# A change to a kernel

A Trainium2 kernel in Tile. Each change is traced through the code before it is run; then its result is given, and at the end why.

## The inputs

From the reference program:

~~~python
kernel_name = 'mk_conv_attn_hybrid_d4_conv_nhwc128_369ff0'
~~~

The reference program's inputs, by name, type and shape:

~~~text
x: float32 [4, 64, 64, 128]
L0_conv_w_in: float32 [128, 512]
L0_conv_conv_w: float32 [3, 3, 1, 256]
L0_conv_conv_b: float32 [256]
L0_conv_w_xproj: float32 [256, 40]
L0_conv_w_dt: float32 [8, 256]
L0_conv_b_dt: float32 [256]
L0_conv_A_log: float32 [256, 16]
L0_conv_D_param: float32 [256]
L0_conv_ln_w: float32 [256]
L0_conv_ln_b: float32 [256]
L0_conv_w_out: float32 [256, 128]
L1_conv_Wf: float32 [128, 128]
L1_conv_bf: float32 [128]
L1_conv_Wi: float32 [128, 128]
L1_conv_bi: float32 [128]
L1_conv_Wd: float32 [128, 128]
L1_conv_bd: float32 [128]
L1_conv_A_real: float32 [64, 7, 7]
L1_conv_A_imag: float32 [64, 7, 7]
L1_conv_B_real: float32 [64, 7, 7]
L1_conv_B_imag: float32 [64, 7, 7]
L2_attn_rotation_params: float32 [16384]
L2_attn_entangle_params: float32 [16384]
L2_attn_Wq: float32 [128, 128]
L2_attn_Wk: float32 [128, 128]
L2_attn_Wv: float32 [128, 128]
L2_ffn_gate_w: float32 [64, 128]
L2_ffn_gate_b: float32 [64]
L2_ffn_weight1: float32 [64, 129, 512]
L2_ffn_weight2: float32 [64, 513, 128]
L3_attn_w_down: float32 [16, 128]
L3_attn_b_down: float32 [16]
L3_attn_in_proj_w: float32 [48, 16]
L3_attn_in_proj_b: float32 [48]
L3_attn_out_proj_w: float32 [16, 16]
L3_attn_out_proj_b: float32 [16]
L3_attn_w_up: float32 [128, 16]
L3_attn_b_up: float32 [128]
L3_attn_gate: float32 [1]
L3_attn_ln_gamma: float32 [128]
L3_attn_ln_beta: float32 [128]
L3_ffn_router_w: float32 [128, 8]
L3_ffn_router_b: float32 [8]
L3_ffn_expert_w: float32 [8, 128, 128]
L3_ffn_expert_b: float32 [8, 128]
~~~

## The kernel

This version passes the check below. Parts that the changes do not touch are left out, as marked.

~~~python
from contextlib import ExitStack
import concourse.bass as bass
from concourse import mybir
from concourse.masks import make_identity
F32 = mybir.dt.float32
U32 = mybir.dt.uint32
AF = mybir.ActivationFunctionType
ALU = mybir.AluOpType
AX = mybir.AxisListType
PSUM = bass.MemoryType.PSUM
DRAM = bass.MemoryType.DRAM
P = 128
B = 4
HW = 64
S = HW * HW
NT = S // P
D = 128
BLK = 512
NBLK = S // BLK
DI = 256
NST = 16
RANK = 8
TC = 64
NCHUNK = S // TC
NH0 = NST // 2
QC = 4
CG = 32
PADW = HW + 2
C = 64
KS = 7
STEPS = 16
UT = 8
E2 = 64
H2 = 512
EG = 4
DK = 16
NH = 4
HD = 4
WIN = 144
STRIDE = 72
HALF = 72
NW = (S - WIN) // STRIDE + 1
COVER = (NW - 1) * STRIDE + WIN
GW = 3
E3 = 8
def tl(pool, shape, tag, dtype=F32, bufs=None):
    return pool.tile(shape, dtype, name=tag, tag=tag, bufs=bufs)
class Common:
    def __init__(self, ctx, tc, cst):
        self.tc, self.nc = tc, tc.nc
        nc = tc.nc
        pool = ctx.enter_context(tc.tile_pool(name="common", bufs=1))
        self.pool = pool
        self.ident = tl(pool, [P, P], "ident")
        make_identity(nc, self.ident)
        self.gmat = tl(pool, [P, P], "gmat")
        nc.sync.dma_start(self.gmat, cst["gmat"])
        self.ones = tl(pool, [P, P], "ones")
        nc.vector.memset(self.ones, 1.0)
        self.eps5 = tl(pool, [P, 1], "eps5")
        nc.vector.memset(self.eps5, 1e-5)
        self.tiny = tl(pool, [P, 1], "tiny")
        nc.vector.memset(self.tiny, 1e-8)
    def rsqrt(self, out, var, tmp):
        nc = self.nc
        nc.scalar.activation(tmp, var, AF.Sqrt, bias=self.eps5[:, 0:1])
        nc.vector.reciprocal(out, tmp)
    def load_transposed(self, dst, src, pool, pp, tag, cols=P):
        nc = self.nc
        rows = src.shape[0]
        w = tl(pool, [P, P], "lt_in")
        nc.sync.dma_start(w[0:rows, 0:cols], src)
        ps = tl(pp, [P, BLK], tag)
        nc.tensor.transpose(ps[0:cols, 0:rows], w[0:rows, 0:cols], self.ident[0:rows, 0:rows])
        nc.vector.tensor_copy(dst, ps[0:cols, 0:rows])
    def transpose4(self, dst, src, pp, tag, act):
        nc = self.nc
        ps = tl(pp, [P, BLK], tag)
        for i in range(4):
            nc.tensor.transpose(ps[:, i * P : (i + 1) * P], src[:, i, :], self.ident)
        if act:
            nc.scalar.copy(dst, ps)
        else:
            nc.vector.tensor_copy(dst, ps)
    def group_norm(self, xT, stats, pool, pp, tag):
# ... lines 86 to 117 left out
            )
def softplus(nc, out, x, u, w):
    nc.scalar.activation(u, u, AF.Exp, scale=-1.0)
    nc.vector.tensor_scalar(w, u, 1.0, None, ALU.add)
    nc.vector.scalar_tensor_tensor(u, w, 1.0, u, ALU.subtract, ALU.subtract)
    nc.scalar.activation(w, w, AF.Ln)
    nc.vector.scalar_tensor_tensor(out, x, 0.0, u, ALU.max, ALU.subtract)
    nc.vector.tensor_tensor(out, out, w, ALU.add)
def layer0(cm, x, W, x1, also, kept):
    tc, nc = cm.tc, cm.nc
    wl = kept.enter_context(tc.tile_pool(name="l0k", bufs=1))
    dr = kept.enter_context(tc.tile_pool(name="l0dram", bufs=2, space=DRAM))
    with ExitStack() as ctx:
        ctx.enter_context(nc.allow_non_contiguous_dma(reason="parameters laid over partitions"))
        wp = ctx.enter_context(tc.tile_pool(name="l0w", bufs=1))
        big = ctx.enter_context(tc.tile_pool(name="l0big", bufs=3))
        tmp = ctx.enter_context(tc.tile_pool(name="l0t", bufs=10))
        t4 = ctx.enter_context(tc.tile_pool(name="l0t4", bufs=4))
        yb = ctx.enter_context(tc.tile_pool(name="l0y", bufs=2))
        p2 = ctx.enter_context(tc.tile_pool(name="l0p2", bufs=2))
        db = ctx.enter_context(tc.tile_pool(name="l0db", bufs=3, space=PSUM))
        pp = ctx.enter_context(tc.tile_pool(name="l0pp", bufs=1, space=PSUM))
        w_in = tl(wp, [P, 4 * P], "w_in")
        nc.sync.dma_start(w_in, W["w_in"])
        w_xp = tl(wp, [P, 2, RANK + 2 * NST], "w_xp")
        nc.sync.dma_start(w_xp, W["w_xproj"].rearrange("(h p) o -> p h o", p=P))
        w_dt = tl(wp, [RANK, DI], "w_dt")
        nc.sync.dma_start(w_dt, W["w_dt"])
        w_out = tl(wl, [P, 2, D], "w_out")
        nc.sync.dma_start(w_out, W["w_out"].rearrange("(h p) o -> p h o", p=P))
        vec = tl(wl, [P, 5, 2], "vec")
        for i, name in enumerate(("conv_b", "b_dt", "D_param", "ln_w", "ln_b")):
            nc.sync.dma_start(vec[:, i, :], W[name].rearrange("(h p) -> p h", p=P))
        A = tl(wp, [P, 2, 2, NH0], "A")
        for p in range(2):
            nc.sync.dma_start(
                A[p * TC : (p + 1) * TC].rearrange("p h g n -> p (h g) n"),
                W["A_log"][:, p * NH0 : (p + 1) * NH0].rearrange("(g d) n -> d g n", d=TC),
            )
        nc.scalar.activation(A, A, AF.Exp)
        nc.vector.tensor_scalar(A, A, -1.0, None, ALU.mult)
        d4 = tl(wp, [P, 2], "d4")
        nc.vector.tensor_scalar(d4, vec[:, 2, :], 4.0, None, ALU.mult)
        avg = tl(wl, [P, P], "avg")
        nc.vector.memset(avg, 1.0 / DI)
        mask = tl(wp, [P, TC], "mask")
        nc.vector.tensor_copy(mask[0:TC, :], cm.ident[0:TC, 0:TC])
        nc.vector.tensor_copy(mask[TC:P, :], cm.ident[TC:P, TC:P][:, ::-1])
        flip = tl(wp, [P, P], "flip")
        nc.vector.memset(flip, 0.0)
        for p in range(2):
            half = slice(p * TC, (p + 1) * TC)
            nc.vector.tensor_copy(flip[half, half], cm.ident[half, half][:, ::-1])
        both = tl(wp, [P, TC], "both")
        nc.vector.tensor_copy(both[0:TC, :], cm.ident[0:TC, 0:TC])
        nc.vector.tensor_copy(both[TC:P, :], cm.ident[TC:P, TC:P])
        cdiag = tl(wp, [3 * CG, 8, 3, CG], "cdiag")
        three = tl(wp, [3 * CG, CG], "three")
        cw = tl(wp, [3 * CG, 3, 8], "cw")
        for dy in range(3):
            rows = slice(dy * CG, (dy + 1) * CG)
            nc.vector.tensor_copy(three[rows], cm.ident[rows, rows])
            for dx in range(3):
                nc.sync.dma_start(
                    cw[rows, dx, :], W["conv_w"][dy, dx, 0].rearrange("(g p) -> p g", p=CG)
                )
        for g in range(8):
            for dx in range(3):
                nc.scalar.activation(
                    cdiag[:, g, dx, :], three, AF.Copy, scale=cw[:, dx, g : g + 1]
                )
        dA = []
        for i in range(2):
            t = tl(wp, [P, QC, 2, NH0, TC], f"dA{i}")
            for c in range(QC):
                nc.vector.memset(t[:, c, :, :, 0:1], 0.0)
            dA.append(t)
        yp = tl(pp, [P, 2, 2, TC], "yp")
        BT = tl(wp, [P, NCHUNK, NST], "BT")
        xc_d = tl(dr, [8, CG, PADW * PADW + 2], "xc_d", bufs=1)
        padded = []
        for i in range(2):
            t = tl(wp, [P, 8, PADW], f"padded{i}")
            nc.vector.memset(t, 0.0)
            padded.append(t)
        for h in range(2):
            frame = xc_d[4 * h : 4 * h + 4].rearrange("g p s -> (g p) s")
            line = padded[h].rearrange("p r w -> p (r w)")
            nc.sync.dma_start(frame[:, 0:PADW], line[:, 0:PADW])
            nc.sync.dma_start(frame[:, (PADW - 1) * PADW :], line[:, 0 : PADW + 2])
        dg_d = tl(dr, [NCHUNK, P, NST * TC], "dg_d", bufs=1)
        img = {}
        def begin(b):
            img[b] = {
                "zs": tl(dr, [P, 2, S], "zs"),
                "dl": tl(dr, [2, P, S], "dl_d"),
                "ct": tl(dr, [NCHUNK, NST, TC], "ct_d"),
                "xT": tl(dr, [2, S, P], "xT_d"),
                "dT": tl(dr, [2, NCHUNK, 2, TC, P], "dT_d"),
                "y0": tl(dr, [P, 2, S], "y0_d"),
                "yr": tl(dr, [P, 2, S], "yr_d"),
            }
        def tokens(b, k, pool=tmp):
            xb = tl(pool, [P, 4, D], "t2k")
            nc.sync.dma_start(
                xb, x[b, k * BLK : (k + 1) * BLK, :].rearrange("(t p) c -> p t c", p=P)
            )
            return xb
        def turned(ps, src):
            for i in range(4):
                nc.tensor.transpose(ps[:, i * P : (i + 1) * P], src[:, i, :], cm.ident)
        def front(b, bank):
            begin(b)
            stats = tl(p2, [P, NBLK, 6], "gn_st", bufs=1)
            xb = tokens(b, 0)
            for k in range(NBLK):
                ps = bank()
                turned(ps, xb)
                nc.vector.bn_stats(stats[:, k, :], ps)
                xb = tokens(b, (k + 1) % NBLK)
                yield
            mv = tl(p2, [P, 2], "gn_mv", bufs=1)
            nc.vector.bn_aggr(mv, stats)
            yield
            pm = bank()
            nc.tensor.matmul(pm[:, 0:1], lhsT=cm.gmat, rhs=mv[:, 0:1], start=True, stop=True)
            gm = tl(p2, [P, 4], "gn_s", bufs=1)
            nc.vector.tensor_copy(gm[:, 0:1], pm[:, 0:1])
            dv = tl(p2, [P, 2], "gn_d", bufs=1)
            nc.vector.tensor_tensor(dv[:, 0:1], mv[:, 0:1], gm[:, 0:1], ALU.subtract)
            nc.vector.scalar_tensor_tensor(
                dv[:, 1:2], dv[:, 0:1], dv[:, 0:1], mv[:, 1:2], ALU.mult, ALU.add
            )
            yield
            pv = bank()
            nc.tensor.matmul(pv[:, 0:1], lhsT=cm.gmat, rhs=dv[:, 1:2], start=True, stop=True)
# ... lines 254 to 259 left out
            for k in range(NBLK):
                cols = slice(k * BLK, (k + 1) * BLK)
                ps = bank()
                turned(ps, xb)
# ... lines 264 to 270 left out
                for i in (2, 3, 0, 1):
# ... lines 272 to 275 left out
                    if i > 1:
                        t = tl(tmp, [P, BLK], "t2k")
                        nc.scalar.activation(t, ps, AF.Silu)
                        nc.sync.dma_start(img[b]["zs"][:, i - 2, cols], t)
                    else:
                        nc.scalar.copy(
                            padded[i][:, :, 1 : HW + 1], ps.rearrange("p (r w) -> p r w", w=HW)
# ... lines 283 to 289 left out
        def shifted(i, pool, tag):
            k, h = divmod(i, 2)
            x3 = [tl(pool, [3 * CG, 2, 8 * PADW], tag) for _ in range(2)]
            for dy in range(3):
                s0 = (8 * k + dy) * PADW
                for i in range(2):
                    nc.sync.dma_start(
                        x3[i][dy * CG : (dy + 1) * CG],
                        xc_d[4 * h + 2 * i : 4 * h + 2 * i + 2, :, s0 : s0 + 8 * PADW]
                        .rearrange("g p s -> p g s"),
                    )
            return x3
        def middle(b, bank, pool, tag, ahead):
            ready = [shifted(i, pool, tag) for i in range(ahead)]
            for k in range(NBLK):
                cols = slice(k * BLK, (k + 1) * BLK)
                xa = []
                for h in range(2):
# ... lines 308 to 328 left out
                    for i in range(4):
                        nc.tensor.transpose(
                            ps[:, i * P : (i + 1) * P], xa[h][:, i * P : (i + 1) * P], cm.ident
                        )
                    t = tl(tmp, [P, 4, P], "t2k")
# ... lines 334 to 338 left out
                ps = bank()
                n = RANK + 2 * NST
                for h in range(2):
                    nc.tensor.matmul(
# ... lines 343 to 350 left out
                nc.sync.dma_start(
                    img[b]["ct"][8 * k : 8 * k + 8].rearrange("c n t -> n c t"),
                    xd[RANK + NST : n, :].rearrange("n (c t) -> n c t", t=TC),
                )
                yield
                ps = bank()
                pb = ps[:, 0 : 8 * NST].rearrange("p (c n) -> p c n", n=NST)
                for c in range(8):
                    for j in range(2):
                        nc.tensor.matmul(
                            pb[j * TC : (j + 1) * TC, c, :],
                            lhsT=xr[0:n, c, :] if j else xd[0:n, c * TC : (c + 1) * TC],
                            rhs=cm.ident[0:n, RANK : RANK + NST], start=True, stop=True,
                        )
                nc.vector.tensor_copy(BT[:, 8 * k : 8 * k + 8, :], pb)
# ... lines 366 to 391 left out
                for h in range(2):
                    t = None
                    for j in range(2):
                        ps = bank()
                        if j == 0:
                            for i in range(4):
                                nc.tensor.transpose(
                                    ps[:, i * P : (i + 1) * P], rs[h][:, i * P : (i + 1) * P],
                                    cm.ident,
                                )
                        else:
                            nc.tensor.matmul(
                                ps, lhsT=flip, rhs=t.rearrange("p t c -> p (t c)"),
# ... lines 405 to 414 left out
        def back(b, bank, tmp=tmp, t4=t4):
            def fetched(k, *names):
                ts = [tl(t4, [P, 2, BLK], "t4k") for _ in names]
                for t, name in zip(ts, names):
                    nc.sync.dma_start(t, img[b][name][:, :, k * BLK : (k + 1) * BLK])
                return ts
            (y0,) = fetched(0, "y0")
            yield
            for k in range(NBLK):
                cols = slice(k * BLK, (k + 1) * BLK)
                xr = tokens(b, k, tmp)
                y, zl = fetched(k, "yr", "zs")
# ... lines 427 to 475 left out
        def place(I):
            u, c = divmod(I, NCHUNK)
            return divmod(u, 2) + (c,)
        def views(t, c):
            return (
                t[:, c * TC : (c + 1) * TC],
                t[:, c::TC],
                t[:, S - (c + 1) * TC : S - c * TC],
                t[:, TC - 1 - c :: TC],
            )
        def load(q):
            b, h, c = place(q * QC)
            cols = slice(c * TC, (c + QC) * TC)
            dp = tl(p2, [P, 2, QC, TC], "dp")
            for p in range(2):
                nc.sync.dma_start(
                    dp[p * TC : (p + 1) * TC].rearrange("p g c t -> p g (c t)"),
                    img[b]["dl"][h, :, cols].rearrange("(g d) t -> d g t", d=TC),
                )
            return {"dp": dp, "dA": dA[q % 2], "h": h}
        def begun(w):
            h, dp = w["h"], w["dp"]
            a0 = tl(p2, [P, QC, 2, NH0], "a0")
            for g in range(2):
                nc.gpsimd.tensor_tensor(
                    a0[:, :, g, :], A[:, h, g, :].unsqueeze(1).to_broadcast([P, QC, NH0]),
                    dp[:, g, :, 0:1].to_broadcast([P, QC, NH0]), ALU.mult,
                )
            w["a0"] = a0
        def decay(w, part):
            for gn in range(4 * part, 4 * part + 4):
                g, n = divmod(gn, NH0)
                nc.scalar.activation(
                    w["dA"][:, :, g, n, 1:], w["dp"][:, g, :, 1:],
                    AF.Exp, scale=A[:, w["h"], g, n : n + 1],
                )
        def fetch(I):
            b, h, c = place(I)
            ct = tl(p2, [P, NH0, TC], "ct", bufs=4)
            for p in range(2):
                nc.sync.dma_start(
                    ct[p * TC : (p + 1) * TC].rearrange("p n t -> p (n t)"),
                    img[b]["ct"][c, p * NH0 : (p + 1) * NH0, :].rearrange("n t -> (n t)")
                    .unsqueeze(0).to_broadcast([TC, NH0 * TC]),
                )
            xo = tl(p2, [P, 2, P], "xo", bufs=3)
            dt = tl(p2, [P, P], "dt", bufs=3)
            nc.sync.dma_start(dt, img[b]["dT"][h, c].rearrange("j r c -> (j r) c"))
            xT = img[b]["xT"][h]
            rows = (
                slice(c * TC, (c + 1) * TC), slice(c, S, TC),
                slice(S - (c + 1) * TC, S - c * TC), slice(TC - 1 - c, S, TC),
            )
            for j in range(2):
                for kp in range(2):
                    nc.sync.dma_start(
                        xo[j * TC : (j + 1) * TC, kp, :], xT[rows[2 * j + kp], :]
                    )
            dg = tl(p2, [P, NST, TC], "dg", bufs=3)
            if h:
                nc.sync.dma_start(dg, dg_d[c].rearrange("p (n t) -> p n t", t=TC))
            inp[I] = {"ct": ct, "xo": xo, "dg": dg, "dt": dt}
        def first(w):
            nc.scalar.activation(w["a0"], w["a0"], AF.Exp)
        def start(I):
            b, h, c = place(I)
            return {"c": c, "h": h, "w": quads[I // QC], **inp.pop(I)}
        def diagonal(q):
            if q["h"]:
                return
            for n in range(NST):
                nc.scalar.activation(
                    q["dg"][:, n, :], mask, AF.Copy, scale=BT[:, q["c"], n : n + 1]
                )
            nc.sync.dma_start(dg_d[q["c"]], q["dg"].rearrange("p n t -> p (n t)"))
        def inputs(q):
            q["du"] = tl(p2, [P, 2, P], "du")
            nc.vector.tensor_tensor(
                q["du"], q["xo"], q["dt"].unsqueeze(1).to_broadcast([P, 2, P]), ALU.mult
            )
        def products(q, kp):
            bs = [tl(db, [P, 2 * NH0, TC], "db") for _ in range(2)]
            for g in range(2):
                for j in range(2):
                    half = slice(j * TC, (j + 1) * TC)
                    for p in range(2):
                        nc.tensor.matmul(
                            bs[j][p * TC : (p + 1) * TC, g * NH0 : (g + 1) * NH0, :],
                            lhsT=q["du"][half, kp, g * TC : (g + 1) * TC],
                            rhs=q["dg"][half, p * NH0 : (p + 1) * NH0, :],
                            start=True, stop=True,
                        )
            return bs
        def scan(I, q, kp, bs, st, old, new):
            c = q["c"]
            us = slice(2 * kp, 2 * kp + 2)
            for j in range(2):
                u = 2 * kp + j
                if c:
                    nc.vector.tensor_tensor(
                        bs[j][:, :, 0], bs[j][:, :, 0], old[:, u, :], ALU.add
                    )
                nc.vector.tensor_tensor_scan(
                    st[:, u].rearrange("p n t -> p (n t)"),
                    q["w"]["dA"][:, c % QC].rearrange("p g n t -> p (g n t)"),
                    bs[j].rearrange("p n t -> p (n t)"),
                    0.0, ALU.mult, ALU.add,
                )
            if c + 1 < NCHUNK:
                nc.gpsimd.tensor_tensor(
                    new[:, us, :], st[:, us, :, TC - 1],
                    quads[(I + 1) // QC]["a0"][:, (c + 1) % QC]
                    .rearrange("p g n -> p (g n)").unsqueeze(1)
                    .to_broadcast([P, 2, 2 * NH0]),
                    ALU.mult,
                )
            sv = st[:, us].rearrange("p j (g n) t -> p (j g) (n t)", g=2)
            nc.gpsimd.tensor_tensor(
                sv, sv,
                q["ct"].rearrange("p n t -> p (n t)").unsqueeze(1)
                .to_broadcast([P, 4, NH0 * TC]),
                ALU.mult,
            )
        def total(I, part):
            b, h, c = place(I)
            st = states[I]
            if part == 0:
                if c % 8 == 0:
                    for i in range(2):
                        ys[i] = tl(yb, [P, 8 * TC], f"yr{i}")
                if c % (NCHUNK // 2) == 0:
                    ys[2] = tl(yb, [P, HW, TC], "yc")
            for n in range(4 * part, 4 * part + 4):
                for p in range(2):
                    nc.tensor.matmul(
                        yp[p * TC : (p + 1) * TC], lhsT=both,
                        rhs=st[:, :, p * NH0 + n, :], start=(n == 0), stop=(n == NH0 - 1),
                    )
            if part == 0:
                return
            r = c % 8
# ... lines 617 to 620 left out
            for j in range(2):
                for kp in range(2):
                    yj = yp[:, kp, j, :]
                    nc.scalar.copy(vs[2 * j + kp], yj[:, ::-1] if j else yj)
            del states[I]
            if r == 7:
                for i, r0 in enumerate((c - 7, NCHUNK - 1 - c)):
                    to = img[b]["yr"][:, h, r0 * TC : (r0 + 8) * TC]
                    if c < NCHUNK // 2:
                        nc.sync.dma_start(to, ys[i])
                    else:
                        nc.gpsimd.dma_start(to, ys[i], accum_op=ALU.add)
            if c % (NCHUNK // 2) == NCHUNK // 2 - 1:
                for r in range(2):
                    rows = slice(r * S // 2, (r + 1) * S // 2)
                    nc.gpsimd.dma_start(
                        img[b]["y0"][:, h, rows],
                        ys[2].rearrange("p r w -> p (r w)")[:, rows], accum_op=ALU.add,
                    )
        def turn_bank():
            return tl(db, [P, BLK], "db")
        def own_bank():
            return tl(pp, [P, BLK], "bg")
        def run(*gens):
            for g in gens:
                yield from g
        for _ in run(front(0, turn_bank), middle(0, turn_bank, t4, "t4k", 2)):
            pass
        N = 2 * B * NCHUNK
        states, quads, inp, ys = {}, {0: load(0), 1: load(1)}, {}, [None] * 3
        carry = None
        begun(quads[0])
        first(quads[0])
        for part in range(4):
            decay(quads[0], part)
        fetch(0)
        fetch(1)
        nxt = start(0)
        diagonal(nxt)
        inputs(nxt)
        beside, clock = None, [0]
        def wait(I):
            while clock[0] < I:
                yield
        engines = {mybir.EngineType.PE, mybir.EngineType.Activation, mybir.EngineType.DVE}
        with tc.manual_schedule(engines=engines):
            for I in range(N):
                b, h, c = place(I)
                clock[0] = I
                if h == 0 and c == 5:
                    gens = [back(b - 1, own_bank) if b else also(
                        padded[0][:, 0:4, 1 : HW + 1], tmp, t4, own_bank
                    )]
                    if b + 1 < B:
                        gens += [
                            front(b + 1, own_bank), wait(I - c + NCHUNK),
                            middle(b + 1, own_bank, t4, "t4k", 2),
                        ]
                    beside = run(*gens)
                if h and c == NCHUNK - QC - 1:
                    for _ in beside:
                        pass
                now, nxt = nxt, None
                if c % QC == QC - 1 and I + QC + 1 < N:
                    quads[I // QC + 2] = load(I // QC + 2)
                if c % QC == 0:
                    quads.pop(I // QC - 1, None)
                w = quads.get(I // QC + 1)
                if I + 2 < N:
                    fetch(I + 2)
                st = tl(big, [P, 4, 2 * NH0, TC], "big")
                states[I] = st
                new = tl(p2, [P, 4, 2 * NH0], "cy")
                if I + 1 < N:
                    nxt = start(I + 1)
                    diagonal(nxt)
                bs = products(now, 0)
                scan(I, now, 0, bs, st, carry, new)
                if I > 1:
                    total(I - 2, 0)
                if beside:
                    next(beside, None)
                if w:
                    if c % QC == 1:
# ... lines 705 to 707 left out
                    decay(w, c % QC)
                bs = products(now, 1)
                if nxt:
                    inputs(nxt)
                scan(I, now, 1, bs, st, carry, new)
                if beside:
                    next(beside, None)
                if I > 1:
                    total(I - 2, 1)
                if beside and h == 0 and c % 4 == 2:
                    next(beside, None)
                carry = new
            for I in range(N - 2, N):
                for part in range(2):
                    total(I, part)
        return lambda bank, tmp, t4: back(B - 1, bank, tmp, t4)
def spectra(cm, W, cst, sp_d, kern, tmp, t4, bank):
# ... lines 725 to 739 left out
    def table(k):
        dft = tl(tmp, [P, BLK], "t2k")
        nc.sync.dma_start(dft, cst["dft"][:, k * BLK : (k + 1) * BLK])
        return dft
    dft = table(0)
    tiny = cm.tiny[:, 0:1]
    for k in range(NBLK):
# ... lines 747 to 776 left out
        nc.vector.tensor_tensor(w[:, 0], w[:, 3], w[:, 0], ALU.mult)
        u, half = divmod(k, 2)
        tok = slice(4 * half, 4 * half + 4)
        nc.sync.dma_start(sp_d[:, u, 0:4, tok].rearrange("p a t c -> p a (t c)"), pl)
        nc.sync.dma_start(sp_d[:, u, 4, tok].rearrange("p t c -> p (t c)"), w[:, 0])
        yield
def recurrence_and_attention(cm, x1, W, V, G, sp_d, x2, xh_d, lg_d, last):
    tc, nc = cm.tc, cm.nc
    with ExitStack() as ctx:
        ctx.enter_context(nc.allow_non_contiguous_dma(reason="parameters laid over partitions"))
        wp = ctx.enter_context(tc.tile_pool(name="rw", bufs=1))
        wcat = tl(wp, [P, 3, P], "wcat")
        bcat = tl(wp, [P, 3, P], "bcat")
        for i, name in enumerate(("f", "i", "d")):
            nc.sync.dma_start(wcat[:, i, :], W["W" + name])
            nc.sync.dma_start(bcat[:, i, :], W["b" + name].unsqueeze(0).to_broadcast([P, P]))
        nc.vector.tensor_scalar(bcat[:, 0, :], bcat[:, 0, :], 2.0, None, ALU.add)
        wq = tl(wp, [P, P], "wq")
        wk = tl(wp, [P, P], "wk")
# ... lines 796 to 804 left out
        with tc.tile_pool(name="rwp", bufs=2) as lp, tc.tile_pool(
            name="rwps", bufs=2, space=PSUM
        ) as pp:
            foldT = tl(lp, [P, P], "foldT", bufs=1)
            neg = tl(lp, [1, P], "neg", bufs=1)
            nc.vector.memset(neg, -1.0)
            nc.vector.tensor_copy(foldT, cm.ident)
            nc.sync.dma_start(foldT[P - 1 : P, 0 : P - 1], neg[:, 0 : P - 1])
            nc.vector.memset(foldT[:, P - 1 : P], 0.0)
            def product(dst, lhsT, rhs):
                ps = tl(pp, [P, BLK], "mm")
                nc.tensor.matmul(ps[:, 0:P], lhsT=lhsT, rhs=rhs, start=True, stop=True)
                nc.vector.tensor_copy(dst, ps[:, 0:P])
# ... lines 818 to 820 left out
            ):
                a, b, c = [tl(lp, [P, P], f"lw{i}") for i in range(3)]
                cm.load_transposed(a, V[pre].rearrange("(d e) -> d e", e=D), lp, pp, "mm")
                cm.load_transposed(b, V[name], lp, pp, "mm")
                product(c, a, b)
                product(dst, foldT, c)
# ... lines 827 to 830 left out
            b = tl(lp, [P, P], "lw1")
            cm.load_transposed(b, V["Wv"], lp, pp, "mm")
            product(wv[:, 0:D], foldT, b)
            nc.vector.tensor_copy(wv[:, D : D + 1], cm.ident[:, P - 1 : P])
            cm.load_transposed(gwT, G["gate_w"], lp, pp, "mm")
        bp = ctx.enter_context(tc.tile_pool(name="rb", bufs=2))
        up = ctx.enter_context(tc.tile_pool(name="ru", bufs=1))
        p2 = ctx.enter_context(tc.tile_pool(name="r2", bufs=2))
        ep = ctx.enter_context(tc.tile_pool(name="re", bufs=3))
        qk = ctx.enter_context(tc.tile_pool(name="rqk", bufs=4, space=PSUM))
        avp = ctx.enter_context(tc.tile_pool(name="rav", bufs=2, space=PSUM))
        bg = ctx.enter_context(tc.tile_pool(name="rbg", bufs=1, space=PSUM))
        dr = ctx.enter_context(tc.tile_pool(name="rdram", bufs=2, space=DRAM))
        img = {}
        def free_bank():
            return tl(qk, [P, BLK], "qk")
        def own_bank():
            return tl(bg, [P, BLK], "bg")
        def block_bank():
            return tl(bg, [P, BLK], "blk")
        def rows(a, b, k):
            return a[b, k * BLK : (k + 1) * BLK, :].rearrange("(t p) c -> p t c", p=P)
        def turned(ps, src):
            for i in range(4):
                nc.tensor.transpose(ps[:, i * P : (i + 1) * P], src[:, i, :], cm.ident)
        def inverse_root(out, var):
            nc.vector.tensor_scalar(out, var, 1e-5, None, ALU.add)
            nc.gpsimd.tensor_tensor(
                out, out, qrow[:, P - 1 : P].to_broadcast([P, out.shape[1]]), ALU.pow
            )
        def query(b, k, bank):
            cols = slice(k * BLK, (k + 1) * BLK)
            ps = bank()
            xT = img[b]["xT"][:, cols]
# ... lines 865 to 876 left out
        def prepare(b, bank):
            me = img[b] = {
                "x": tl(bp, [P, NT, D], "x"), "xT": tl(bp, [P, S], "xT"),
                "nk": tl(bp, [P, NT], "nk"), "t": tl(dr, [1, S, D], "t"), "a": {},
            }
            stats = tl(up, [P, NBLK, 6], "gn_st")
# ... lines 883 to 915 left out
            for i in range(2):
                nc.vector.tensor_scalar(
                    both[:, i, :], cm.ident, gm[:, 2 + i : 3 + i], None, ALU.mult
                )
            yield
# ... lines 921 to 932 left out
        def unit(b, u, bank, gm, both):
            me = img[b]
            us = slice(u * UT, (u + 1) * UT)
            sh = [P, UT, 2, C]
            xt = tl(p2, [P, UT, D], "xt")
# ... lines 938 to 965 left out
            def fl(a):
                return a.rearrange("p t r c -> p (t r c)")
            def fh(a):
                return a.rearrange("p t c -> p (t c)")
            def rc(a):
                return a.rearrange("p t (r c) -> p t r c", c=C)
            fg, ig, h = [rc(z[:, i]) for i in range(3)]
            xn, t1, t2 = [tl(up, sh, n) for n in ("xn", "t1", "t2")]
            def tt(out, a, b, op):
                nc.vector.tensor_tensor(out, a, b, op)
                return out
# ... lines 977 to 983 left out
            yield
            nc.vector.tensor_scalar(fl(t2), fl(t1), 1.0, None, ALU.add)
            yield
            yield
# ... lines 988 to 1000 left out
            def both2(a):
                return a.unsqueeze(2).to_broadcast(sh)
# ... lines 1003 to 1017 left out
            yield
            def half(tag):
                return tl(up, [P, UT, C], tag)
            def stt(out, a, x, b, op0, op1):
                nc.vector.scalar_tensor_tensor(fh(out), fh(a), x, fh(b), op0, op1)
                return out
            def square(out, a):
                nc.scalar.activation(fh(out), fh(a), AF.Square)
                return out
            fr, fi = fg[:, :, 0, :], fg[:, :, 1, :]
            de = tt(half("de"), fr, fi, ALU.mult)
            tt(de, de, n2, ALU.mult)
            yield
            tr = tt(half("tr"), fr, fi, ALU.add)
            tt(tr, tr, ar, ALU.mult)
            yield
            trq = square(half("trq"), tr)
            deq = square(half("deq"), de)
            b1 = stt(half("b1"), tr, 1.0, de, ALU.add, ALU.mult)
            yield
            tt(t1, inp, both2(ar), ALU.mult)
# ... lines 1039 to 1042 left out
            yield
            tr2 = stt(half("tr2"), de, -2.0, trq, ALU.mult, ALU.add)
            tr2q = square(half("tr2q"), tr2)
            de4 = square(half("de4"), deq)
            yield
            p1 = stt(trq, tr, 1.0, trq, ALU.add, ALU.add)
# ... lines 1049 to 1055 left out
            tr4q = square(deq, tr4)
            pm = tt(half("pm"), tr, tr2, ALU.mult)
            yield
            qm = tt(tr2, tr2, de, ALU.add)
# ... lines 1060 to 1075 left out
            yield
            bs = tt(tr, tr, be, ALU.mult)
            tt(bs, bs, al, ALU.subtract)
            yield
            tt(bs, bs, p1, ALU.mult)
            stt(be, b1, 1.0, be, ALU.subtract, ALU.mult)
            yield
            tt(bs, bs, be, ALU.subtract)
            yield
            tt(t1, t1, fg, ALU.mult)
# ... lines 1086 to 1088 left out
            yield
            tt(t1, t1, both2(bs), ALU.mult)
            yield
            tt(inp, inp, xt.rearrange("p t (r c) -> p t r c", c=C), ALU.add)
# ... lines 1093 to 1121 left out
            for i in range(2):
                k = 2 * u + i
                cols = slice(k * BLK, (k + 1) * BLK)
                ps = bank()
                turned(ps, x[:, 4 * k : 4 * k + 4, :])
# ... lines 1127 to 1131 left out
                for j in range(4):
                    tok = slice(j * P, (j + 1) * P)
                    nc.tensor.matmul(
                        ps[:, tok], lhsT=me["xT"][:, cols][:, tok], rhs=wk, start=True, stop=True
# ... lines 1136 to 1144 left out
                yield
            nc.vector.tensor_scalar(me["nk"][:, us], me["nk"][:, us], -1.0, None, ALU.mult)
            yield
        def finish(b, k):
# ... lines 1149 to 1172 left out
        def gate(b, k):
# ... lines 1174 to 1198 left out
            yield
            half = slice(b % 2 * E2, (b % 2 + 1) * E2)
            ps = block_bank()
            nc.tensor.matmul(ps[half, :], lhsT=gwT, rhs=xhT, start=True, stop=True)
            lg = tl(p3, [P, BLK], "lg")
            nc.scalar.activation(lg[half, :], ps[half, :], AF.Identity, bias=gb[half, :])
            nc.sync.dma_start(lg_d[half, b // 2, k * BLK : (k + 1) * BLK], lg[half, :])
            yield
        with ExitStack() as l0:
            tmp = l0.enter_context(tc.tile_pool(name="rl2k", bufs=5))
            t4 = l0.enter_context(tc.tile_pool(name="rl4k", bufs=4))
            turn = [0]
            def either_bank():
                turn[0] += 1
                return own_bank() if turn[0] % 2 else block_bank()
            rest = last(either_bank, tmp, t4)
            for i, _ in enumerate(prepare(0, free_bank)):
                if i % 2:
                    next(rest, None)
            for _ in rest:
                pass
        p3 = ctx.enter_context(tc.tile_pool(name="r3", bufs=2))
        NP = NT // 2
        seq = [(b, k, p) for b in range(B) for k in range(NBLK) for p in range(NP)]
        avs, res, es, done = {}, {}, {}, {}
        own, side = None, iter(())
        def scores(g):
            b, k, p = seq[g]
# ... lines 1227 to 1239 left out
        def steps(*gens):
            for s in gens:
                yield from s
        engines = {mybir.EngineType.PE, mybir.EngineType.Activation, mybir.EngineType.DVE}
        with tc.manual_schedule(engines=engines):
            scores(0)
# ... lines 1246 to 1248 left out
            for g, (b, k, p) in enumerate(seq):
                if k == 0 and p == 0:
                    own = prepare(b + 1, own_bank) if b + 1 < B else iter(())
                if p == 0:
                    for _ in side:
# ... lines 1254 to 1269 left out
                if g + 2 < len(seq):
                    scores(g + 2)
                next(own, None)
                if g + 2 < len(seq):
                    nc.scalar.activation(es[g + 2], es[g + 2], AF.Exp)
                next(own, None)
                e = es.pop(g)
                for j in range(2):
# ... lines 1278 to 1282 left out
                    if j == 0 or p % 2:
                        next(own, None)
                next(side, None)
            for _ in steps(finish(*seq[-1][0:2]), gate(*seq[-1][0:2])):
                pass
def experts(cm, W, xa, xh_d, lg_d, x2):
    tc, nc = cm.tc, cm.nc
    NC2 = H2 // P
    with ExitStack() as ctx:
        ctx.enter_context(nc.allow_non_contiguous_dma(reason="small rows"))
        wl = ctx.enter_context(tc.tile_pool(name="xwl", bufs=5))
        wp = ctx.enter_context(tc.tile_pool(name="xw", bufs=1))
        mm = ctx.enter_context(tc.tile_pool(name="xmm", bufs=6, space=PSUM))
        acc = ctx.enter_context(tc.tile_pool(name="xacc", bufs=2, space=PSUM))
        dr = ctx.enter_context(tc.tile_pool(name="xdram", bufs=1, space=DRAM))
# ... lines 1298 to 1319 left out
        AHEAD = 5
# ... lines 1321 to 1323 left out
        with tc.tile_pool(name="xb", bufs=1) as bp, tc.tile_pool(name="x2", bufs=2) as p2:
            for pr in range(2):
# ... lines 1326 to 1331 left out
                nc.vector.reciprocal(sm[:, 2:3], sm[:, 1:2])
                nc.vector.tensor_scalar(lg, lg, sm[:, 2:3], None, ALU.mult)
                top = tl(p2, [P, 8], "top")
                nc.vector.max(top, lg)
# ... lines 1336 to 1339 left out
                for k in range(NBLK):
# ... lines 1341 to 1349 left out
                    cm.transpose4(
                        wT.rearrange("p a c -> p (a c)"),
                        lg[:, k * BLK : (k + 1) * BLK].rearrange("p (a c) -> p a c", c=P),
                        mm, "mm", act=True,
                    )
                    for j in range(4):
                        for i in range(2):
                            half = slice(i * E2, (i + 1) * E2)
                            nc.tensor.matmul(
                                po[half, 0:D], lhsT=wT[:, j, half], rhs=xs[i][:, j, :],
                                start=(4 * k + j == 0), stop=(4 * k + j == NT - 1),
                            )
                pe = tl(p2, [P, D], "pe")
                nc.scalar.copy(pe, po[:, 0:D])
                ps = tl(mm, [P, BLK], "mm")
                nc.tensor.transpose(ps[:, 0:P], pe, cm.ident)
                nc.vector.tensor_copy(
                    pooled[:, :, 2 * pr : 2 * pr + 2],
                    ps[:, 0:P].rearrange("p (i e) -> p e i", e=E2),
                )
        oe_d = tl(dr, [B, E2, D], "oe_d")
        oute = tl(wp, [P, 2, D], "oute")
        with tc.tile_pool(name="xh", bufs=3) as hp:
            for e0 in range(0, E2, EG):
                w1, w2, b1 = ready.pop(0)
                ph = tl(mm, [P, H2], "mm")
                for j in range(EG):
                    nc.tensor.matmul(
# ... lines 1378 to 1384 left out
                hT = tl(hp, [P, NC2, P], "hT")
                cm.transpose4(hT.rearrange("p c h -> p (c h)"), hh, mm, "mm", act=False)
                po = tl(acc, [P, BLK], "acc")
                for c in range(NC2):
                    for j in range(EG):
                        col = slice(32 * j, 32 * j + 32)
                        nc.tensor.matmul(
                            po[col, 0:D], lhsT=hT[:, c, col], rhs=w2[:, j, c, :],
# ... lines 1393 to 1405 left out
        with tc.tile_pool(name="xt", bufs=6) as tp:
            for b in range(B):
                half = slice((b % 2) * E2, (b % 2 + 1) * E2)
                for k in range(NBLK):
                    t = tl(tp, [P, 4, D], "t")
                    nc.sync.dma_start(
                        t, xa[b, k * BLK : (k + 1) * BLK, :].rearrange("(t p) c -> p t c", p=P)
                    )
                    ps = tl(mm, [P, 4, D], "mm")
                    for i in range(4):
                        tok = slice((4 * k + i) * P, (4 * k + i + 1) * P)
                        nc.tensor.matmul(
                            ps[:, i, :], lhsT=wt[half, b // 2, tok], rhs=oute[half, b // 2, :],
                            start=True, stop=True,
                        )
# ... lines 1421 to 1424 left out
def layer3(cm, W, M, cst, x2, out):
    tc, nc = cm.tc, cm.nc
    R = DK + 1
    G = 4
    NM = (NW + G - 1) // G
    QC = 96
    QN = 2 * WIN // QC
    with ExitStack() as ctx:
        ctx.enter_context(nc.allow_non_contiguous_dma(reason="parameters laid over partitions"))
        wp = ctx.enter_context(tc.tile_pool(name="cw", bufs=1))
        bp = ctx.enter_context(tc.tile_pool(name="cb", bufs=1))
        p2 = ctx.enter_context(tc.tile_pool(name="c2", bufs=2))
        tp = ctx.enter_context(tc.tile_pool(name="ct", bufs=2))
        qp = ctx.enter_context(tc.tile_pool(name="cq", bufs=2))
        ep = ctx.enter_context(tc.tile_pool(name="ce", bufs=10))
        sp = ctx.enter_context(tc.tile_pool(name="cs", bufs=2, space=PSUM))
        pp = ctx.enter_context(tc.tile_pool(name="cp", bufs=2, space=PSUM))
        op = ctx.enter_context(tc.tile_pool(name="co", bufs=1, space=PSUM))
        xp = ctx.enter_context(tc.tile_pool(name="cx", bufs=1, space=PSUM))
        dr = ctx.enter_context(tc.tile_pool(name="cdram", bufs=2, space=DRAM))
        wdT = tl(wp, [P, DK], "wdT")
        cm.load_transposed(wdT, W["w_down"], p2, pp, "mm")
        bdn = tl(wp, [P, DK], "bdn")
        nc.sync.dma_start(bdn, W["b_down"].unsqueeze(0).to_broadcast([P, DK]))
# ... lines 1449 to 1455 left out
        wuT = tl(wp, [DK, D], "wuT")
        cm.load_transposed(wuT, W["w_up"], p2, pp, "mm", cols=DK)
        wo = tl(wp, [DK, R], "wo")
        nc.sync.dma_start(wo[:, 0:DK], W["out_proj_w"])
# ... lines 1460 to 1466 left out
        SQ = S // 4
        at = tl(wp, [P, SQ], "at")
# ... lines 1469 to 1523 left out
        def own_bank():
            return tl(xp, [P, BLK], "x")
        def shared_bank():
            return tl(pp, [P, BLK], "mm")
        def free_bank():
            return tl(sp, [P, 2, BLK], "s")[:, 0, :]
        def rows(a, b, k):
            return a[b, k * BLK : (k + 1) * BLK, :].rearrange("(t p) c -> p t c", p=P)
        def block(a, b, k, tag="tin"):
            t = tl(tp, [P, 4, D], tag)
            nc.sync.dma_start(t, rows(a, b, k))
            return t
# ... lines 1536 to 1551 left out
        def normalise(dst, src, rs):
            for i in range(4):
                nc.scalar.activation(
                    dst[:, i, :], src[:, i, :], AF.Identity,
                    bias=rs[:, 1, i : i + 1], scale=rs[:, 0, i : i + 1],
                )
        def turned4(ps, src):
            for i in range(4):
                nc.tensor.transpose(ps[:, i * P : (i + 1) * P], src[:, i, :], cm.ident)
# ... lines 1561 to 1615 left out
                def three():
                    return bank()[:, 0 : GW * WIN].rearrange("p (m q) -> p m q", q=WIN)
# ... lines 1618 to 1819 left out
        NB = NBLK // 2
        NTH = NT // 2
        def chosen(b, bank):
            me = img[b]
            for half in range(2):
                yield from some(me["t"], b, NB * half, bank)
# ... lines 1826 to 1933 left out
        AHEAD = 4
        LAST = B * NM
        light, heavy = [], []
        def step(todo):
            while todo:
                try:
                    next(todo[0])
                    return
                except StopIteration:
                    todo.pop(0)
        def passed(b, bank):
            yield from back(b, bank)
            if b + 1 < B:
                heavy.append(chosen(b, own_bank))
        def last():
            for half in range(2):
                while img[B - 1].get("done", 0) < NB * (half + 1):
                    yield
                yield from some(img[B - 1]["t"], B - 1, NB * half, free_bank)
# ... lines 1953 to 1995 left out
def hybrid_kernel(tc, I, cst, out):
    def part(prefix):
        return {k[len(prefix) :]: v for k, v in I.items() if k.startswith(prefix)}
    nc = tc.nc
    x = I["x"].rearrange("b r w c -> b (r w) c")
    out = out.rearrange("b r w c -> b (r w) c")
    with ExitStack() as ctx:
        cm = Common(ctx, tc, cst)
        dram = ctx.enter_context(tc.tile_pool(name="x1", bufs=1, space=DRAM))
        x1 = tl(dram, [B, S, D], "x1")
        sp_d = tl(dram, [P, NT // UT, 5, UT, C], "sp_d")
        def also(*a):
            return spectra(cm, part("L1_conv_"), cst, sp_d, *a)
# ... lines 2009 to 2020 left out
_INS = (
# ... lines 2022 to 2034 left out
_OUT = (B, HW, HW, D)
def _constants():
    import numpy as np
    gmat = np.kron(np.eye(P // 4), np.full((4, 4), 0.25)).astype(np.float32)
    iota = np.tile(np.arange(E3, dtype=np.float32), (P, 1))
# ... lines 2040 to 2049 left out
def kernel(**inputs):
# ... lines 2051 to 2055 left out
    arrays, I, cst = {}, {}, {}
    for group, names in ((I, {n: inputs[n] for n in _INS}), (cst, _constants())):
        for name, a in names.items():
            a = np.ascontiguousarray(a)
            arrays[f"in_{name}"] = a
            group[name] = nc.dram_tensor(
                f"in_{name}", a.shape, mybir.dt.from_np(a.dtype), kind="ExternalInput"
            ).ap()
    out = nc.dram_tensor("out_0", _OUT, F32, kind="ExternalOutput").ap()
# ... lines 2065 to 2069 left out
~~~

## The check

Each version is built for the chip and then run in the instruction-level simulator with its race detector on. The run must end, and the outputs must be finite and agree with the reference within bounds. A version can fail by a data race, a semaphore race, a deadlock, NaN or inf, wrong values, a read of memory that it has not written, or a refusal by the build. The simulator fills memory that was never written with NaN and refuses most reads of bytes that still belong to an earlier tile. Tile gives a tile its slot at its first write; tiles of one tag take their slots in the order in which the code first writes them, while other ready work may be reordered; a deadlock over slots is found when the kernel is built.

## Change 1, to the kernel above

~~~diff
--- before.py
+++ after.py
@@ -24,6 +24,7 @@
 NCHUNK = S // TC
 NH0 = NST // 2
 QC = 4
+QR = 32
 CG = 32
 PADW = HW + 2
 C = 64
@@ -160,9 +161,11 @@
         nc.vector.tensor_scalar(d4, vec[:, 2, :], 4.0, None, ALU.mult)
         avg = tl(wl, [P, P], "avg")
         nc.vector.memset(avg, 1.0 / DI)
-        mask = tl(wp, [P, TC], "mask")
-        nc.vector.tensor_copy(mask[0:TC, :], cm.ident[0:TC, 0:TC])
-        nc.vector.tensor_copy(mask[TC:P, :], cm.ident[TC:P, TC:P][:, ::-1])
+        mask = tl(wp, [P, QR], "mask")
+        for r in range(4):
+            rows = slice(r * QR, (r + 1) * QR)
+            part = cm.ident[rows, rows]
+            nc.vector.tensor_copy(mask[rows, :], part[:, ::-1] if r > 1 else part)
         flip = tl(wp, [P, P], "flip")
         nc.vector.memset(flip, 0.0)
         for p in range(2):
@@ -205,7 +208,7 @@
             line = padded[h].rearrange("p r w -> p (r w)")
             nc.sync.dma_start(frame[:, 0:PADW], line[:, 0:PADW])
             nc.sync.dma_start(frame[:, (PADW - 1) * PADW :], line[:, 0 : PADW + 2])
-        dg_d = tl(dr, [NCHUNK, P, NST * TC], "dg_d", bufs=1)
+        dg_d = tl(dr, [NCHUNK, P, NST * QR], "dg_d", bufs=1)
         img = {}
         def begin(b):
             img[b] = {
@@ -531,9 +534,9 @@
                     nc.sync.dma_start(
                         xo[j * TC : (j + 1) * TC, kp, :], xT[rows[2 * j + kp], :]
                     )
-            dg = tl(p2, [P, NST, TC], "dg", bufs=3)
+            dg = tl(p2, [P, NST, QR], "dg", bufs=3)
             if h:
-                nc.sync.dma_start(dg, dg_d[c].rearrange("p (n t) -> p n t", t=TC))
+                nc.sync.dma_start(dg, dg_d[c].rearrange("p (n t) -> p n t", t=QR))
             inp[I] = {"ct": ct, "xo": xo, "dg": dg, "dt": dt}
         def first(w):
             nc.scalar.activation(w["a0"], w["a0"], AF.Exp)
@@ -553,18 +556,33 @@
             nc.vector.tensor_tensor(
                 q["du"], q["xo"], q["dt"].unsqueeze(1).to_broadcast([P, 2, P]), ALU.mult
             )
+        def after(later, earlier):
+            tc.add_manual_dep(
+                later.ins, earlier.ins.name,
+                mybir.DependencyInfo(
+                    mybir.DependencyClass.Sync, mybir.DependencyReason.DATA
+                ),
+                reason="row groups of one bank",
+            )
         def products(q, kp):
             bs = [tl(db, [P, 2 * NH0, TC], "db") for _ in range(2)]
-            for g in range(2):
-                for j in range(2):
-                    half = slice(j * TC, (j + 1) * TC)
-                    for p in range(2):
-                        nc.tensor.matmul(
-                            bs[j][p * TC : (p + 1) * TC, g * NH0 : (g + 1) * NH0, :],
-                            lhsT=q["du"][half, kp, g * TC : (g + 1) * TC],
-                            rhs=q["dg"][half, p * NH0 : (p + 1) * NH0, :],
-                            start=True, stop=True,
-                        )
+            mm = None
+            for half in range(2):
+                if half:
+                    nc.tensor.drain()
+                for i in range(8):
+                    j, r, p = i // 4, i // 2 % 2, i % 2
+                    g = r ^ half
+                    rows = slice((2 * j + r) * QR, (2 * j + r + 1) * QR)
+                    t0 = (r ^ j) * QR
+                    nc.tensor.matmul(
+                        bs[j][
+                            p * TC : (p + 1) * TC, g * NH0 : (g + 1) * NH0, t0 : t0 + QR
+                        ],
+                        lhsT=q["du"][rows, kp, g * TC : (g + 1) * TC],
+                        rhs=q["dg"][rows, p * NH0 : (p + 1) * NH0, :],
+                        start=True, stop=True,
+                    )
             return bs
         def scan(I, q, kp, bs, st, old, new):
             c = q["c"]
~~~

### Trace

1. The diff, in order.
 - Constant `QR = 32` is added.
 - `mask` shrinks from [128, 64] to [128, 32]. It is filled by four DVE copies from diagonal 32×32 blocks of `cm.ident`, reversed for r = 2 and 3. The locals `rows` and `part` are new at that place.
 - `dg_d` (DRAM) becomes [64, 128, 16·32].
 - Tag `dg` in `p2` (three slots) becomes [128, 16, 32], and its load uses `t=QR`.
 - A helper `after` is added.
 - `products` now issues 16 matmuls with K = 32 in two groups of 8, with `nc.tensor.drain()` between them, into the two `db` tiles.

2. `QR` and `mask`. Trips r = 0..3 write rows 0-31, 32-63, 64-95 and 96-127, so every partition and all 32 columns are written. Input and output of each copy start on the same partition and each covers one quadrant. For r = 0, 1, row 32r+i has its one at column i. For r = 2, 3 it is at column 31−i. `part` is later rebound by `for part in range(4)`, and `decay` and `total` take `part` as parameters, so the name harms nothing. `rows` is rebound before its next printed use.

3. `dg` and `dg_d`. `diagonal` writes `q["dg"][:, n, :]` from `mask`, [128, 32] to [128, 32], for n = 0..15: all 512 elements. The store to `dg_d[q["c"]]` is 512 wide on both sides. The load rearranges 512 as 16·32 into [128, 16, 32]. With h = 0, ScalarE fills the slot; with h = 1 the DMA does. Could h = 1 read a stale or unwritten chunk? At h = 1, c = 0, h = 0 of the same image stored `dg_d[0]` earlier in code, and `dg_d` is a tile with tracked dependencies. Every chunk 0..63 is stored before its load. SBUF use falls: `dg` goes from 4096 to 2048 bytes per slot, `mask` from 256 to 128.

4. Is anything still reading 64 columns of `mask` or `dg`? The printed readers are `diagonal`, the load and store, and `products`, all on the new width. Parts of `middle` are left out and are not guessed at.

5. Does the index arithmetic of `products` give the old result? The old output is bs[j][p, g, n, t] = sum over rows of du·mask·B, with t = row for j = 0 and t = 63−row for j = 1.
 - j = 0, r = 0: rows 0-31, `t0 = 0`, row i goes to t = i. Right.
 - j = 0, r = 1: rows 32-63, `t0 = 32`, row 32+i goes to t = 32+i. Right.
 - j = 1, r = 0: rows 64-95, `t0 = (0 ^ 1) * 32 = 32`. Local row i goes to 32+31−i = 63−i. Right.
 - j = 1, r = 1: rows 96-127, `t0 = 0`. Local row 32+i goes to 31−i = 63−(32+i). Right.
 The removed terms were products with mask zeros.

6. Is every column written? `g = r ^ half`. Half 0 gives (r, g) = (0, 0), (1, 1); half 1 gives (0, 1), (1, 0). For each j and p all four pairs of g and r occur, so both banks get t 0-31 and 32-63 for n = 0..7. A `db` tile is 16·64·4 = 4096 bytes, two banks; each matmul writes 8·32 = 256 columns with an outer step of 64, inside bank g. The later scan reads no unwritten element.

7. `start=True` in half 1 clears the written-bits of a bank that half 0 filled. Does that lose data? It clears bits, not data, and no matmul here accumulates. The columns are disjoint (t0 = 0 against 32), so half 0's data stays.

8. Operand legality. `lhsT` is [32, 64] and `rhs` [32, 8, 32], both starting at partition 0, 32, 64 or 96. Output starts at 0 or 64 with M = 64. These match the positions that the Trainium skill's TensorE page allows for row and column tiles. Whether the 32×64 combination is refused is not stated there; it composes a row group with two column groups.

9. The dangerous place: row tiles sharing a bank. The skill's PSUM page says that writes from different row tiles of one tiling mode into one bank × quadrant collide, and queue order alone does not separate them. Half 0, by i:
 - i = 0, 1: row group 0, bs[0] bank 0, p = 0 and 1.
 - i = 2, 3: row group 1, bs[0] bank 1.
 - i = 4, 5: row group 2, bs[1] bank 0.
 - i = 6, 7: row group 3, bs[1] bank 1.
 Each bank has one row group. The p pair has the same rows and disjoint partitions, which is permitted.

10. Half 1: row group 0 goes to bs[0] bank 1, group 1 to bs[0] bank 0, group 2 to bs[1] bank 1, group 3 to bs[1] bank 0. Within the half, each bank again has one group. Across halves, bs[0] bank 1 was written by group 1 (i = 2, 3) and is now written by group 0 (i = 0). What orders them? `after` is never called and `mm` stays None, so neither orders anything. What stands there is `if half: nc.tensor.drain()`. By the PSUM page a drain waits until the engine is fully idle, unlike a nop, so half 0 has landed before half 1 starts.

11. Can the drain move, having no operands? Every printed call of `products` is inside `tc.manual_schedule(engines=engines)`, which lists PE, so PE appears to keep code order there: eight matmuls, drain, eight matmuls. The drain waits only for earlier PE work, and the earlier matmuls' slot waits resolve without anything after the drain. No cycle.

12. Across calls. `db` has three slots and each call takes two. A reused slot needs the earlier readers to be done. The DVE add and scan read all of `bs[j]`, both banks, and so wait for its last matmul. The next call's row groups are thus ordered behind the previous ones through DVE. Uses by `turn_bank` before the loop release in the same way. `yp` and `bg` are other banks.

13. Does DVE read a bank while PE writes it? The scan of bs[0] waits for half 1's i = 3, and PE may then still write bs[1], which is two other banks. No pair collides.

14. Weighing. Values, coverage and widths close by steps 2 to 7. The riskiest access is half 1's i = 0 into bs[0] bank 1 after row group 1's writes, closed by `nc.tensor.drain()`. The residual doubt is whether the race detector credits a drain without a semaphore, and after that the tile shape. The forecast is a pass; if it fails, a data race between row groups is likeliest.

Verdict before the run: it passes the check (chance of passing: 72 in 100).

### Result

The version passed the check. It also gave the right result on a Trainium2 chip.

## Why change 1 passed

A near version failed with a data race:

~~~text
PsumBankConflict: PSUM bank conflict (core 0): PE WRITE(db_1820) and the earlier PE WRITE(db_1820) both use PSUM bank 2, partitions 0-31, and nothing orders them: the earlier instruction is PE instruction #595 and engine PE is only synchronized with PE instructions through #594. PSUM collision: two Tensor Engine matmuls from different row tiles (stationary operands at SBUF partitions 0 and 32, tiling mode 32x64) write the same PSUM bank quadrant (partitions 0-63 and 0-63) without ordering. The PE array runs different row tiles of one tiling mode concurrently; on trn2 this is NRT error 1004 (PSUM_COLLISION) at 4 or more fp32 columns per matmul and silently wrong sums at 1-2 columns.
[cut]
~~~

From that version to this one:

~~~diff
--- before.py
+++ after.py
@@ -557,13 +557,23 @@
                 q["du"], q["xo"], q["dt"].unsqueeze(1).to_broadcast([P, 2, P]), ALU.mult
             )
+        def after(later, earlier):
+            tc.add_manual_dep(
+                later.ins, earlier.ins.name,
+                mybir.DependencyInfo(
+                    mybir.DependencyClass.Sync, mybir.DependencyReason.DATA
+                ),
+                reason="row groups of one bank",
+            )
         def products(q, kp):
             bs = [tl(db, [P, 2 * NH0, TC], "db") for _ in range(2)]
-            for j, r, g in (
-                (0, 0, 0), (0, 1, 1), (1, 0, 0), (1, 1, 1),
-                (0, 1, 0), (0, 0, 1), (1, 1, 0), (1, 0, 1),
-            ):
-                rows = slice((2 * j + r) * QR, (2 * j + r + 1) * QR)
-                t0 = (1 - r if j else r) * QR
-                for p in range(2):
+            mm = None
+            for half in range(2):
+                if half:
+                    nc.tensor.drain()
+                for i in range(8):
+                    j, r, p = i // 4, i // 2 % 2, i % 2
+                    g = r ^ half
+                    rows = slice((2 * j + r) * QR, (2 * j + r + 1) * QR)
+                    t0 = (r ^ j) * QR
                     nc.tensor.matmul(
                         bs[j][
~~~

The riskiest place is the start of the second group in `products`. In the first group each bank belongs to one row group: `bs[0]` bank 0 to rows 0-31, `bs[0]` bank 1 to rows 32-63, and the two banks of `bs[1]` to rows 64-95 and 96-127. With `g = r ^ half` the second group swaps the row groups inside each tile, so every bank is written by a different row tile. `nc.tensor.drain()` stands between the groups. `after` is never called and `mm` stays `None`, so neither orders anything.

The near version had the same kind of order, with the second four triples swapping `g`, but no drain. Its message names two PE writes to `db_1820`, bank 2, with stationary operands at partitions 0 and 32 and nothing ordering them behind PE #595. The pair is likely `(0, 0, 0)` and `(0, 1, 0)` at `p = 0`, the first such meeting in code order.

The rule is in the PSUM page of the Trainium skill and in the message: different row tiles of one tiling mode must not write one bank and quadrant unordered. The same page says that drain waits until the engine is fully idle. The simulator's pass shows that its detector accepts the drain, and the chip separately gave the right result.

The trace in hindsight. Step 10 decided it: it found the bank swap between the groups and closed it with the drain, while noting that `after` is unused. Step 9's bank and row-group table recounts correctly, as do 256 columns per matmul and 4096 bytes per `db` tile. Step 4 left `middle` open because its lines are partly left out, and step 11's "PE appears to keep code order there" is a guess about `manual_schedule`. The pass settles the two open doubts of step 14: the detector credits a drain, and the tile shape of step 8 is accepted. The near version's message names that shape as mode 32x64.

To carry over. When a matmul is split into K = 32 row tiles, list for each PSUM bank and quadrant which row tile writes it and in what order. Where a second row tile follows a first, find the drain or wait between them, since a helper that is only defined orders nothing.
